# A change to a kernel

A Trainium2 kernel in raw Bass for eight cores. Each change is traced through the code before it is run; then its result is given, and at the end why.

## The inputs

From the reference program:

~~~python
kernel_name = 'mk_seq_postln_d1_jaxref_4096_dffe32'
def setup_inputs(seed: int = 0):
    np.random.seed(seed)
    _w = jnp.asarray
    def _L0_attn_setup():
        import jax, jax.numpy as jnp
        import numpy as np
        EMB_DIM = 4096
        N_HEADS = 32
        QKV_DIM = EMB_DIM // N_HEADS
        B, S = (4, 4096)
        key = jax.random.key(seed)
        ks = jax.random.split(key, 7)
        std = 1.0 / np.sqrt(EMB_DIM)
        x = jax.random.normal(ks[0], (B, S, EMB_DIM), dtype=jnp.float32)
        Wq = jax.random.normal(ks[1], (EMB_DIM, QKV_DIM, N_HEADS), dtype=jnp.float32) * std
        bq = jnp.zeros((QKV_DIM, N_HEADS), dtype=jnp.float32)
        Wk = jax.random.normal(ks[2], (EMB_DIM, QKV_DIM, 1), dtype=jnp.float32) * std
        bk = jnp.zeros((QKV_DIM, 1), dtype=jnp.float32)
        Wv = jax.random.normal(ks[3], (EMB_DIM, QKV_DIM, 1), dtype=jnp.float32) * std
        bv = jnp.zeros((QKV_DIM, 1), dtype=jnp.float32)
        return {'x': x, 'Wq': Wq, 'bq': bq, 'Wk': Wk, 'bk': bk, 'Wv': Wv, 'bv': bv}
    _L0_attn_in = _L0_attn_setup()
    def _L0_ffn_setup():
        import jax, jax.numpy as jnp
        import numpy as np
        SCALING = 32.0 / 16.0
        key = jax.random.key(seed)
        ks = jax.random.split(key, 7)
        B, T, D, O, R, E = (4, 2048, 4096, 4096, 16, 8)
        x = jax.random.normal(ks[0], (B, T, D), dtype=jnp.float32)
        base_W = jax.random.normal(ks[1], (O, D), dtype=jnp.float32) * D ** (-0.5)
        base_b = jax.random.normal(ks[2], (O,), dtype=jnp.float32) * 0.01
        router_W = jax.random.normal(ks[3], (2 * E - 1, D), dtype=jnp.float32) * D ** (-0.5)
        router_b = jax.random.normal(ks[4], (2 * E - 1,), dtype=jnp.float32) * 0.01
        A = jax.random.normal(ks[5], (E, R, D), dtype=jnp.float32) * D ** (-0.5)
        Bm = jax.random.normal(ks[6], (E, O, R), dtype=jnp.float32) * R ** (-0.5)
        assigned_idx = 0
        others = [i for i in range(E) if i != assigned_idx]
        expert_map = jnp.array([assigned_idx] * E + others, dtype=jnp.int32)
        return {'x': x, 'base_W': base_W, 'base_b': base_b, 'router_W': router_W, 'router_b': router_b, 'A': A, 'B': Bm, 'expert_map': expert_map}
    _L0_ffn_in = _L0_ffn_setup()
    _d = {
        "L0_attn_x": _L0_attn_in["x"],
        "L0_attn_Wq": _L0_attn_in["Wq"],
        "L0_attn_bq": _L0_attn_in["bq"],
        "L0_attn_Wk": _L0_attn_in["Wk"],
        "L0_attn_bk": _L0_attn_in["bk"],
        "L0_attn_Wv": _L0_attn_in["Wv"],
        "L0_attn_bv": _L0_attn_in["bv"],
        "L0_ffn_base_W": _L0_ffn_in["base_W"],
        "L0_ffn_base_b": _L0_ffn_in["base_b"],
        "L0_ffn_router_W": _L0_ffn_in["router_W"],
        "L0_ffn_router_b": _L0_ffn_in["router_b"],
        "L0_ffn_A": _L0_ffn_in["A"],
        "L0_ffn_B": _L0_ffn_in["B"],
        "L0_ffn_expert_map": _L0_ffn_in["expert_map"],
    }
    _x0 = _d["L0_attn_x"]
    _d["L0_attn_x"] = jax.random.normal(jax.random.fold_in(jax.random.key(seed), 1), (2, 8192, 4096), dtype=_x0.dtype)
    del _x0
    return _d
~~~

## The kernel

This version passes the check below. Parts that the changes do not touch are left out, as marked.

~~~python
from contextlib import ExitStack
import numpy as np
import ml_dtypes
import concourse.bass as bass
import concourse.mybir as mybir
from concourse.bass_utils import run_bass_kernel_spmd
F32 = mybir.dt.float32
BF16 = mybir.dt.bfloat16
I32 = mybir.dt.int32
AF = mybir.ActivationFunctionType
ALU = mybir.AluOpType
AX = mybir.AxisListType
NT = 2048
T = 16
NCH = 32
D = 4096
NHS = 16
HW = 256
SCALE_Q = 1.0 / float(np.sqrt(128.0))
EPS = 1e-5
NQP = 64
AHEAD = 7
SUMMED = 11
NSTEP = 8 * T
ZCOLS = 13 * HW
NJ = 6
def bf(a):
    return np.ascontiguousarray(a).astype(ml_dtypes.bfloat16)
class Sem:
    def __init__(self, nc, st, name):
        self.h = st.enter_context(nc.semaphore(name))
        self.n = 0
    def inc(self, instr, amount=1):
        instr.then_inc(self.h, amount)
        self.n += amount
        return self.n
class Ring:
    def __init__(self, nc, st, name, r):
        self.s = [Sem(nc, st, f"{name}{i}") for i in range(r)]
        self.r = r
        self.i = 0
    def issue(self, eng, out, in_):
        self.s[self.i % self.r].inc(eng.dma_start(out, in_), 16)
        self.i += 1
    def landed(self, eng, i):
        eng.wait_ge(self.s[i % self.r].h, 16 * (i // self.r + 1))
def ahead_order():
    order = [(0, 0), (0, 1), (1, 0), (1, 1)]
    for t in range(2, 12):
        order += [(0, t), (1, t)]
    assert len(order) == 24
    order += [(0, t) for t in range(12, 16)]
    order += [(1, t) for t in range(12, 16)]
    for h in range(2, AHEAD):
        order += [(h, t) for t in range(T)]
    return order
def gemm_mms(n):
    return 18 + n % 2
def beside_order():
    per = sum(gemm_mms(n) for n in range(NSTEP)) / NSTEP
    total = sum(gemm_mms(n) for n in range(NSTEP)) // NCH
    left = {h: list(range(T)) for h in range(AHEAD, 12)}
    order = []
    h = AHEAD
    for j in range(total):
        s0, s1 = j * NCH / per, (j + 1) * NCH / per
        raw = [t for t in left[h] if s1 <= 8 * (t + 1) + 1 and h < SUMMED]
        has = [t for t in left[h] if s0 >= 8 * (t + 1) + 6]
        t = max(raw) if raw else min(has)
        left[h].remove(t)
        order.append((h, t, not raw))
        if not left[h]:
            h += 1
    assert h == 11, h
    return order, left[11]
BESIDE, REST = beside_order()
JOBS = [("z", h, t, False) for h, t in ahead_order()]
NA = len(JOBS)
JOBS += [("z", h, t, o) for h, t, o in BESIDE]
NB = len(JOBS)
AFTER = [("z", 11, t, True) for t in REST[:4]]
AFTER += [("ar", None, 0, True), ("z", 11, REST[4], True), ("ar", None, 1, True),
          ("z", 11, REST[5], True), ("ar", None, 2, True), ("ar", None, 3, True)]
assert len(REST) == 6
for _t in range(T):
    AFTER.append(("d", 12, _t, True))
    if _t + 4 < T:
        AFTER.append(("ar", None, _t + 4, True))
JOBS += AFTER
NJOB = len(JOBS)
RAW = {(h, t): not o for kind, h, t, o in JOBS if kind == "z"}
FIRST, FINAL = {}, {}
RAWEND = {}
STORE = {}
BY_ACT, BY_DVE, BY_AR = {}, {}, {}
for _k, (_kind, _h, _t, _o) in enumerate(JOBS):
    if _h is not None:
        FIRST.setdefault(_h, _k)
        FINAL[_h] = _k
        STORE[_k] = len(STORE)
    if _kind == "z":
        BY_ACT[_k] = len(BY_ACT)
        if not _o:
            RAWEND[_t] = _k
    elif _kind == "d":
        BY_DVE[_k] = len(BY_DVE)
    else:
        BY_AR[_k] = len(BY_AR)
NSTORE = len(STORE)
SLOT = {h: h % 2 for h in range(14)}
SLOT[14], SLOT[15] = 2, 0
TURN = {}
for _h in range(NHS):
    TURN[_h] = sum(1 for g in range(_h) if SLOT[g] == SLOT[_h])
START = np.concatenate([[0], np.cumsum([gemm_mms(n) for n in range(NSTEP)])]).tolist()
def done_step(k):
    e = (k - NA + 1) * NCH
    return next(n for n in range(NSTEP) if START[n + 1] >= e)
W_BEFORE = {2: 2, 3: 7, 4: 20, 5: 32, 6: 45}
V_AFTER = {7: 0, 15: 1, 28: 2, 31: 3}
NZA = 8
W_TILE = {h: (done_step(FINAL[h - 2]) + 2) // 8 + 1 for h in (9, 10, 11, 12)}
assert max(W_TILE.values()) < T, W_TILE
SUM_AT = {9: W_TILE[9] + 1, 10: W_TILE[10] + 1}
def row_home(t):
    return t if t < 6 else t - 6
SLOTS_U = (4, 9, 14, 19, 24, 29)
SLOTS_V = (10, 21)
PER = [0, 0, 7, 7, 7] + [8] * 9 + [3, 0]
assert sum(PER) == NJ * T
ROWS_AFTER = {0: [3], 1: [4], 2: [5], 3: [6], 4: [7], 5: [8], 6: [9, 10], 7: [11], 8: [12],
              9: [13], 10: [14], 11: [15]}
def build_program():
    nc = bass.Bass("TRN2", target_bir_lowering=False, dynamic_dma_scratch_size=4096)
    def dram(name, shape, dt=F32, kind="ExternalInput"):
        return nc.dram_tensor(name, shape, dt, kind=kind).ap()
    xt_d = dram("xt", [T, 128, D])
    wq_d = dram("wq", [NCH, 128, D])
    wk_d = dram("wk", [128, NCH, 128])
    wv_d = dram("wv", [128, NCH, 128])
    bq_d = dram("bq", [128, 32])
    bk_d = dram("bk", [128])
    bv_d = dram("bv", [128])
    wt_d = dram("wt", [NHS, 128, NCH, HW])
    bb_d = dram("bb", [D])
    ar_d = dram("ar", [128, NCH, 143])
    rb_d = dram("rb", [15])
    bt_d = dram("bt", [128, D])
    em_d = dram("emap", [15], I32)
    y_d = dram("y", [NT, D], F32, "ExternalOutput")
    scr_b = dram("scr_b", [128], F32, "Internal")
    z_d = dram("z", [NT, ZCOLS], BF16, "Internal")
    p = np.arange(128)
    eye = np.eye(128, dtype=np.float32)
    id_h = nc.inline_tensor(bf(eye), "c_id")
    idf_h = nc.inline_tensor(eye, "c_idf")
    dm = (p[:, None] % 16 == np.arange(16)[None, :]).astype(np.float32)
    dmask_h = nc.inline_tensor(bf(np.repeat(dm, 128, axis=1)), "c_dmask")
    low = (p % 32 < 16).astype(np.float32)
    m4 = (p[:, None] % 4 == np.arange(4)[None, :]).astype(np.float32)
    sel_h = nc.inline_tensor(
        np.ascontiguousarray(np.concatenate([low[:, None], 1.0 - low[:, None], m4], axis=1)), "c_sel")
    io = np.repeat(np.arange(8, dtype=np.float32), 15)
    iota_h = nc.inline_tensor(bf(np.tile(io.reshape(1, 120), (128, 1))), "c_iota")
    st = ExitStack()
    with st:
        st.enter_context(nc.allow_low_precision(reason="sums in float32, rounded once as stored"))
        mk = lambda name: Sem(nc, st, name)
        base0 = ((nc.sbuf_base + 31) // 32) * 32
        top = nc.sbuf_usable_end
        mem = {}
        def place(at, *what):
            for name, n, dt in what:
                sz = n * (2 if dt is BF16 else 4)
                mem[name] = nc.alloc_sbuf_tensor_at(name, [128, n], dt, offset=at)
                at += (sz + 31) // 32 * 32
            assert at <= top, (what[-1][0], at, top)
            return at
        at = place(base0, ("xT", T * D, BF16))
        wat = at
        at = place(at, ("w0", NCH * HW, BF16), ("w1", NCH * HW, BF16))
        at = place(at, ("wr", SUMMED * HW, BF16), ("std", T, F32), ("ep2", T, F32),
                   ("bn2", T * 54, F32), ("mv2", 2 * T, F32), ("ln2", T, F32), ("rs2", T, F32), ("nmn", T, F32),
                   ("nm2", T, F32))
        regQ = at
        at = place(regQ, ("qk", T * 256, BF16))
        place(regQ, *[(f"wqs{i}", 2048, BF16) for i in range(4)])
        regT = at
        at = place(regT + 8192, ("wqk", NCH * 258, BF16), ("wv", NCH * 128, BF16),
                   ("biasqk", 256, F32))
        regV = at
        at = place(regV, ("vT", NT, BF16))
        place(at, *[(f"za{i}", HW, BF16) for i in range(NZA)])
        at = place(at, *[(f"zo{i}", HW, BF16) for i in range(4)])
        b1 = place(regT, ("qe0", 2048, BF16), ("qe1", 2048, BF16), ("p0", 2048, BF16),
                   ("p1", 2048, BF16), ("dmask", 2048, BF16), ("vm0", 512, BF16),
                   ("vm1", 512, BF16), ("e0", 128, F32), ("ou0", 128, F32))
        wvat = regT + 8192 + NCH * 258 * 2
        assert b1 <= wvat
        b1 = place(wvat, *[(f"km{i}{x}", 128, BF16) for i in range(2) for x in range(2)],
                   ("qm0", 128, BF16), ("qm1", 128, BF16), ("nm", 128, BF16),
                   ("nmsw", 128, BF16), ("tq0", 128, BF16), ("tq1", 128, BF16))
        after_attention = b1
        place(b1, ("t1q", 128, F32))
        b1 = place(b1, ("e1", 128, F32), ("ou1", 128, F32), ("rc", 64, F32))
        place(b1, ("dmask0", 2048, BF16))
        b1 = place(b1, ("sq", 2048, BF16))
        assert b1 <= wvat + NCH * 128 * 2
        b1 = place(b1, ("onef", 128, F32), ("oneb", 128, BF16), ("sxb", 128, F32))
        assert b1 <= regV, (b1, regV)
        place(at, ("sr0", 512, BF16), ("sr1", 512, BF16), ("idm", 128, BF16), ("idf", 128, F32),
              ("sel", 6, F32), ("sxn", T, F32), ("var1", T, F32), ("lnv", T, F32),
              ("rst", T, F32), ("epsc", 1, F32), ("bvc", 1, F32), ("bqc", 1, F32),
              ("bqs", 32, F32), ("kmx", 1, F32), ("kmn", 1, F32))
        c1 = place(regT, ("btb", D, BF16), ("bb8", D, BF16))
        regC = c1
        c1 = place(regC, ("arw", NCH * 143, BF16))
        c1 = place(c1, ("ars0", 143, F32), ("ars1", 143, F32), ("ars2", 143, F32))
        assert c1 <= after_attention, (c1, after_attention)
        c2 = place(regV, ("rbb", 15, F32), ("iota", 120, BF16), ("emi", 15, I32), ("emf", 15, F32),
                   ("oh", 120, F32),
                   ("lg0", 15, F32), ("lg1", 15, F32), ("nmx0", 1, F32), ("nmx1", 1, F32),
                   ("er0", 15, F32), ("er1", 15, F32), ("sme0", 1, F32), ("sme1", 1, F32),
                   ("rcp", 1, F32), ("m8", 8, F32), ("rest", 15, F32), ("ps", 15, F32),
                   ("w8x", 120, F32), ("w8", 8, F32), ("hb0", 128, BF16), ("hb1", 128, BF16))
        assert c2 <= regV + 2 * NT, (c2, regV)
        place(regC, ("w2", NCH * HW, BF16))
        f1 = regC + NCH * HW * 2
        place(f1, ("tm0", 512, F32), ("tm1", 512, F32), *[(f"yo{i}", 512, F32) for i in range(3)])
        w2at = regC
        w12n = (w2at - (wat + NCH * HW * 2)) // 2 + NCH * HW
        w12h = nc.alloc_sbuf_tensor_at("w12", [128, w12n], BF16, offset=wat + NCH * HW * 2)
        m = {k: v.ap() for k, v in mem.items()}
        rows = [nc.alloc_sbuf_tensor_at(f"row{t}", [128, D], BF16,
                                        offset=base0 + row_home(t) * D * 2).ap() for t in range(T)]
        y8 = [nc.alloc_sbuf_tensor_at(f"y8_{q}", [128, 512], F32,
                                      offset=base0 + 10 * D * 2 + q * 2048).ap() for q in range(8)]
        pS = [st.enter_context(nc.psum_tensor(f"pS{i}", [128, 1024], F32)).ap() for i in range(2)]
        pN = st.enter_context(nc.psum_tensor("pN", [128, 512], F32)).ap()
        pM = st.enter_context(nc.psum_tensor("pM", [128, 512], F32)).ap()
        pF = [st.enter_context(nc.psum_tensor(f"pF{i}", [128, 512], F32)).ap() for i in range(2)]
# ... lines 242 to 244 left out
        W = [m[f"w{i}"].rearrange("p (c n) -> p c n", c=NCH) for i in range(3)]
# ... lines 246 to 251 left out
        QE = [m["qe0"], m["qe1"]]
        PB = [m["p0"], m["p1"]]
        KM = [[m["km00"], m["km01"]], [m["km10"], m["km11"]]]
        QM = [m["qm0"], m["qm1"]]
        low_, high_ = m["sel"][:, 0:1], m["sel"][:, 1:2]
        m4_ = [m["sel"][:, 2 + j:3 + j] for j in range(4)]
        def oT(t):
            return qk[:, t, 0:128]
        def hwT(t):
            return qk[:, t, 128:256]
        def slab(h, lo, hi):
            if h in (13, 14):
                return bass.AP(w12h, (h - 13) * (w12n - NCH * HW) + lo * HW,
                               [[w12n, 128], [HW, hi - lo], [1, HW]])
            return W[SLOT[h]][:, lo:hi, :]
        def w12(c):
            return bass.AP(w12h, c * HW, [[w12n, 128], [w12n - NCH * HW, 2], [1, HW]])
# ... lines 269 to 278 left out
        s_bd = mk("s_bd")
        r_z = Ring(nc, st, "s_z", 4)
        r_za = Ring(nc, st, "s_za", NZA)
        s_q = mk("s_q"); s_qe = mk("s_qe"); s_vq = mk("s_vq"); s_ve = mk("s_ve")
        s_c2 = mk("s_c2"); s_pz = mk("s_pz")
# ... lines 284 to 290 left out
        s_hte = mk("s_hte")
        s_u = mk("s_u"); s_vv = mk("s_vv"); s_ue = mk("s_ue"); s_vve = mk("s_vve")
        s_c = mk("s_c"); s_ct = mk("s_ct"); s_ca = mk("s_ca")
        s_row = [[mk(f"s_row{t}_{i}") for i in range(2)] for t in range(6)]
        s_mv = mk("s_mv"); s_l2 = mk("s_l2"); s_r2 = mk("s_r2"); s_n2 = mk("s_n2")
        s_y = mk("s_y"); s_yv = mk("s_yv"); r_y = Ring(nc, st, "s_yd", 3); r_y8 = Ring(nc, st, "s_y8", 8)
        def w_landed(eng, h, j):
            eng.wait_ge(s_w[SLOT[h]][j].h, 16 * (TURN[h] + 1))
        def evicted(eng, k):
            if k in BY_ACT:
                eng.wait_ge(s_ge.h, BY_ACT[k] + 1)
            elif k in BY_DVE:
                eng.wait_ge(s_gd.h, BY_DVE[k] + 1)
            else:
                eng.wait_ge(s_ga.h, BY_AR[k] + 1)
        def corr_jobs(t):
            return range(sum(PER[:t]), sum(PER[:t + 1]))
        with nc.Block() as blk:
            @blk.gpsimd
            def _(g):
                def load_w(h):
                    s = SLOT[h]
                    if h >= 2 and h != 14:
                        before = [x for x in range(h) if SLOT[x] == s][-1]
                        g.wait_ge(s_g.h, FINAL[before] + 1)
                        if before < SUMMED:
                            g.wait_ge(s_wr.h, 4 * (before + 1))
                    for j in range(4):
                        s_w[s][j].inc(g.dma_start(slab(h, 8 * j, 8 * j + 8),
                                                  wt_d[h, :, 8 * j:8 * j + 8, :]), 16)
                for j in range(4):
                    s_x0[j].inc(g.dma_start(xT[:, 0, 8 * j:8 * j + 8, :],
                                            xt_d[0, :, 1024 * j:1024 * j + 1024]), 16)
                    s_w[0][j].inc(g.dma_start(W[0][:, 8 * j:8 * j + 8, :],
                                              wt_d[0, :, 8 * j:8 * j + 8, :]), 16)
                s_x[1].inc(g.dma_start(xT[:, 1, :, :], xt_d[1]), 16)
                load_w(1)
                for t in range(2, T):
                    s_x[t].inc(g.dma_start(xT[:, t, :, :], xt_d[t]), 16)
                    if t == 3:
                        for half in range(2):
                            cs = slice(16 * half, 16 * half + 16)
                            s_wv.inc(g.dma_start(wv[:, cs, :], wv_d[:, cs, :]), 16)
                for half in range(2):
                    cs = slice(16 * half, 16 * half + 16)
                    s_kv.inc(g.dma_start(wqk[:, cs, 128:256], wk_d[:, cs, :]), 16)
                s_one.inc(g.memset(wqk[:, :, 256:257], 1.0))
                for i in range(NQP):
                    for h in W_BEFORE:
                        if W_BEFORE[h] == i:
                            load_w(h)
                    if i >= 4:
                        g.wait_ge(s_wqr.h, i - 3)
                    c, half = i // 2, i % 2
                    r_wq.issue(g, m[f"wqs{i % 4}"], wq_d[c, :, half * 2048:half * 2048 + 2048])
                load_w(7)
                load_w(8)
                def km(a):
                    if a >= 2:
                        g.wait_ge(s_s.h, 8 * (a - 1))
                    k_ = qk[:, a, 128:256]
                    s_km.inc(g.tensor_scalar(out=KM[a % 2][0], in0=k_, scalar1=low_, scalar2=high_,
                                             op0=ALU.mult, op1=ALU.add))
                    s_km.inc(g.tensor_scalar(out=KM[a % 2][1], in0=k_, scalar1=high_, scalar2=low_,
                                             op0=ALU.mult, op1=ALU.add))
                g.wait_ge(s_ve.h, 4)
                g.wait_ge(s_id.h, 48)
                g.wait_ge(s_qe.h, 1)
                km(0)
                g.wait_ge(s_qe.h, T)
                s_pz.inc(g.memset(m["onef"], -1.0 / 128))
                s_pz.inc(g.memset(m["oneb"], 1.0))
                for i in range(2):
                    s_pz.inc(g.memset(m[f"vm{i}"], 0.0))
                g.wait_ge(s_pz.h, 4)
                for i in range(2):
                    dst = bass.AP(mem[f"vm{i}"], 16, [[512, 128], [132, 4], [32, 4], [1, 4]])
                    s_pz.inc(g.memset(dst, 1.0))
                g.wait_ge(s_pz.h, 6)
                def vm(H):
                    a, hf = H // 2, H % 2
                    if H >= 2:
                        g.wait_ge(s_nd.h, 4 * (H - 1))
                    dst = bass.AP(mem[f"vm{H % 2}"], 0, [[512, 128], [132, 4], [32, 4], [1, 4]])
                    src = vT[:, a * 128:a * 128 + 128].rearrange(
                        "p (g f s j) -> p f s g j", g=4, f=2, s=4)[:, hf]
                    s_vm.inc(g.tensor_copy(dst, src))
                vm(0)
                vm(1)
                for a in range(T):
                    for h in W_TILE:
                        if W_TILE[h] == a:
                            load_w(h)
                    if a + 1 < T:
                        km(a + 1)
                        vm(2 * a + 2)
                        vm(2 * a + 3)
                g.wait_ge(s_nd.h, NSTEP)
                for half in range(2):
                    cs = slice(16 * half, 16 * half + 16)
                    s_ar.inc(g.dma_start(arw[:, cs, :], ar_d[:, cs, :]), 16)
                s_bt.inc(g.dma_start(m["btb"], bt_d), 16)
                s_b8.inc(g.dma_start(m["bb8"], bb_d.unsqueeze(0).to_broadcast([128, D])), 16)
                load_w(13)
                g.wait_ge(s_ga.h, T)
                g.wait_ge(s_hw.h, T)
                load_w(14)
                load_w(15)
                for i in range(NJ * T):
                    t, j = i // NJ, i % NJ
                    if j == 0:
                        g.wait_ge(s_row[t % 6][0].h, 16 * (t // 6 + 1))
                    if j == 3:
                        g.wait_ge(s_row[t % 6][1].h, 16 * (t // 6 + 1))
                    g.wait_ge(s_ct.h, i + 1)
                    piece = rows[t][:, j * 512:j * 512 + 512]
                    s_ca.inc(g.tensor_tensor(piece, m[f"tm{i % 2}"], piece, ALU.add))
            @blk.sync
            def _(sy):
                s_id.inc(sy.dma_start(idm, id_h.ap()), 16)
                s_id.inc(sy.dma_start(idf, idf_h.ap()), 16)
                s_id.inc(sy.dma_start(m["sel"], sel_h.ap()), 16)
                s_bq.inc(sy.dma_start(m["bqs"], bq_d), 16)
                s_bv.inc(sy.dma_start(m["bvc"], bv_d.unsqueeze(1)), 16)
                sy.wait_ge(s_bqr.h, 1)
                s_scr.inc(sy.dma_start(scr_b.unsqueeze(1), m["bqc"]), 16)
                sy.wait_ge(s_scr.h, 16)
                s_bqk.inc(sy.dma_start(m["biasqk"][:, 0:128],
                                       scr_b.unsqueeze(0).to_broadcast([128, 128])), 16)
                s_bqk.inc(sy.dma_start(m["biasqk"][:, 128:256],
                                       bk_d.unsqueeze(0).to_broadcast([128, 128])), 16)
                def store_z(k):
                    kind, h, t, o = JOBS[k]
                    evicted(sy, k)
                    ring, zo = (r_za, f"za{k % NZA}") if k < NA else (r_z, f"zo{(STORE[k] - NA) % 4}")
                    ring.issue(sy, z_d[t * 128:t * 128 + 128, h * HW:h * HW + HW], m[zo])
                for k in range(NA):
                    store_z(k)
                    if k == NA - 20:
                        sy.wait_ge(s_ve.h, 4)
                        s_c2.inc(sy.dma_start(m["dmask0"], dmask_h.ap()), 16)
                sy.wait_ge(s_qe.h, T)
                s_c2.inc(sy.dma_start(m["dmask"], dmask_h.ap()), 16)
                for k in range(NA, NB - 6):
                    store_z(k)
                sy.wait_ge(s_vm.h, 2 * T)
                s_c3.inc(sy.dma_start(m["iota"], iota_h.ap()), 16)
                s_c3.inc(sy.dma_start(m["rbb"], rb_d.unsqueeze(0).to_broadcast([128, 15])), 16)
                s_c3.inc(sy.dma_start(m["emi"], em_d.unsqueeze(0).to_broadcast([128, 15])), 16)
                for k in range(NB - 6, NJOB):
                    if k in STORE:
                        store_z(k)
                for i in range(NA - NZA, NA):
                    r_za.landed(sy, i)
                for i in range(NSTORE - NA - 4, NSTORE - NA):
                    r_z.landed(sy, i)
                def load_row(t):
                    if t < 6:
                        sy.wait_ge(s_vv.h, t + 1)
                    elif t < 12:
                        sy.wait_ge(s_y.h, 8 * (t - 6) + 8)
                    else:
                        sy.wait_ge(s_vv.h, t - 5)
                    r = slice(t * 128, t * 128 + 128)
                    s_row[t % 6][0].inc(sy.dma_start(rows[t][:, 0:1536], z_d[r, 0:1536]), 16)
                    s_row[t % 6][1].inc(sy.dma_start(rows[t][:, 1536:ZCOLS], z_d[r, 1536:ZCOLS]), 16)
                def store_y(t):
                    for q in range(8):
                        dst = y_d[t * 128:t * 128 + 128, q * 512:q * 512 + 512]
                        if t < 12:
                            sy.wait_ge(s_y.h, 8 * t + q + 1)
                            r_y.issue(sy, dst, m[f"yo{(8 * t + q) % 3}"])
                        elif t < T - 1:
                            sy.wait_ge(s_y.h, 8 * t + q + 1)
                            r_y8.issue(sy, dst, y8[q])
                        else:
                            if q % 2 == 0:
                                sy.wait_ge(s_y.h, 8 * t + q // 2 + 1)
                            else:
                                sy.wait_ge(s_yv.h, q // 2 + 1)
                            r_y8.issue(sy, dst, y8[q])
                load_row(0)
                load_row(1)
                load_row(2)
                for t in range(T):
                    store_y(t)
                    for x in ROWS_AFTER.get(t, []):
                        load_row(x)
                for i in range(12 * 8 - 3, 12 * 8):
                    r_y.landed(sy, i)
                for i in range(3 * 8, 4 * 8):
                    r_y8.landed(sy, i)
            @blk.tensor
            def _(te):
                def mm(k, c):
                    kind, h, t, o = JOBS[k]
                    out = pF[k % 2]
                    if c == 0:
                        if k < 32 and t > 0:
                            te.wait_ge(s_x[t].h, 16)
                        if k >= 2:
                            evicted(te, k - 2)
                        if o:
                            te.wait_ge(s_fold.h, t + 1)
                        if kind == "ar" and t == 0:
                            te.wait_ge(s_ar.h, 32)
                    if k == 0 and c % 8 == 0:
                        te.wait_ge(s_x0[c // 8].h, 16)
                    if h is not None and k == FIRST[h]:
                        if c % 8 == 0:
                            w_landed(te, h, c // 8)
                        if c == 2 * h:
                            te.wait_ge(s_eye.h, h + 1)
                    if kind == "ar":
                        ins = te.matmul(out[:, 0:143], xT[:, t, c, :], arw[:, c, :],
                                        start=(c == 0), stop=(c == NCH - 1))
                        if c == NCH - 1:
                            s_g.inc(ins)
                        return
                    ins = te.matmul(out[:, 0:HW], xT[:, t, c, :], W[SLOT[h]][:, c, :],
                                    start=(c == 0), stop=(kind == "z" and c == NCH - 1))
                    if c < NCH - 1:
                        return
                    if kind == "d":
                        if t == 0:
                            te.wait_ge(s_bt.h, 16)
                        te.wait_ge(s_hte.h, t + 1)
                        ins = te.matmul(out[:, 0:HW], hwT(t), m["btb"][:, h * HW:h * HW + HW],
                                        start=False, stop=True)
                    s_g.inc(ins)
                def values(gq):
                    bank = pN if gq % 2 == 0 else pM
                    if gq == 0:
                        te.wait_ge(s_wv.h, 32)
                    if gq >= 2:
                        te.wait_ge(s_ve.h, gq - 1)
                    for c in range(NCH):
                        ins = te.matmul(bank.rearrange("p (t n) -> p t n", t=4), wv[:, c, :],
                                        xT[:, 4 * gq:4 * gq + 4, c, :],
                                        start=(c == 0), stop=(c == NCH - 1))
                    s_vq.inc(ins)
                for k in range(NA):
                    for c in range(NCH):
                        mm(k, c)
                    if k in V_AFTER:
                        values(V_AFTER[k])
                te.wait_ge(s_kv.h, 32)
                te.wait_ge(s_wqr.h, NQP)
                te.wait_ge(s_one.h, 1)
                for t in range(T):
                    if t >= 2:
                        te.wait_ge(s_qe.h, t - 1)
                    for c in range(NCH):
                        ins = te.matmul(pS[t % 2][:, 0:257], xT[:, t, c, :], wqk[:, c, 0:257],
                                        start=(c == 0), stop=(c == NCH - 1))
                    s_q.inc(ins)
                def scores(n):
                    a, hf, s = n // 8, (n // 4) % 2, n % 4
                    if s == 0:
                        te.wait_ge(s_km.h, 2 * a + 2)
                        te.wait_ge(s_qx.h, 2 * a + hf + 1)
                    if n >= 1:
                        te.wait_ge(s_ex.h, 2 * n)
                    else:
                        te.wait_ge(s_qe.h, T)
                    for g in range(4):
                        r = slice(32 * g, 32 * g + 32)
                        ins = te.matmul(pC[g], KM[a % 2][hf][r, :],
                                        QE[hf][r, s * 512:s * 512 + 512], start=True, stop=True)
                    s_s.inc(ins)
                def reduce_p(n):
                    H, s = n // 4, n % 4
                    te.wait_ge(s_ex.h, 2 * n + 2)
                    if s == 0:
                        te.wait_ge(s_vm.h, H + 1)
                        if H == 0:
                            te.wait_ge(s_pz.h, 6)
                            te.wait_ge(s_ve.h, 4)
                        else:
                            te.wait_ge(s_xt.h, H)
                    for g in range(4):
                        b = (s * 4 + g) * 32
                        ins = te.matmul(pN[32 * g:32 * g + 32, :], m[f"vm{H % 2}"][:, b:b + 32],
                                        PB[n % 2][:, g * 512:g * 512 + 512],
                                        start=(s == 0), stop=(s == 3))
                    s_nd.inc(ins)
                def turn_e(H):
                    te.wait_ge(s_xt.h, H + 1)
                    if H == 0:
                        te.wait_ge(s_id.h, 48)
                        te.wait_ge(s_ve.h, 4)
                    elif H % 2 == 0:
                        te.wait_ge(s_ot.h, H // 2)
                    elif H >= 3:
                        te.wait_ge(s_vs.h, H // 2)
                    else:
                        te.wait_ge(s_dv.h, 1)
                    s_tr.inc(te.transpose(pM[:, 0:128], m[f"e{H % 2}"], idf))
                def mean_o(a):
                    te.wait_ge(s_dv.h, 2 * a + 2)
                    te.wait_ge(s_sx.h, a + 1)
                    te.matmul(pM[:, 0:128], m["onef"], m[f"ou{a % 2}"], start=True, stop=False)
                    s_mn.inc(te.matmul(pM[:, 0:128], m["sxb"], idf, start=False, stop=True))
                def var_x(a, after):
                    te.wait_ge(s_sq.h, a + 1)
                    te.wait_ge(s_dv.h, after)
                    te.matmul(pM, m["oneb"], m["sr0"], start=True, stop=False)
                    s_vr.inc(te.matmul(pM, m["oneb"], m["sr1"], start=False, stop=True))
                def turn_h(t):
                    te.wait_ge(s_hw.h, t + 1)
                    if t >= 1:
                        te.wait_ge(s_hte.h, t)
                    else:
                        te.wait_ge(s_vs.h, T)
                    s_ht.inc(te.matmul(pM[:, 0:128], m[f"hb{t % 2}"], idm, start=True, stop=True))
                k, c = NA, 0
                for n in range(NSTEP):
                    a, i = n // 8, n % 8
# ... lines 609 to 646 left out
                def unit_u(t):
                    out = pF[t % 2]
                    if t < 2:
                        evicted(te, NJOB - 2 + t)
                        assert (NJOB - 2 + t) % 2 == t % 2
                    else:
                        te.wait_ge(s_ue.h, t - 1)
                    for c in range(NCH):
# ... lines 655 to 668 left out
                def unit_v(t):
                    out = pV[t % 2][:, 0:HW]
                    if t == 0:
                        te.wait_ge(s_xt.h, 2 * T)
                    elif t == 1:
                        te.wait_ge(s_hte.h, T)
                    else:
                        te.wait_ge(s_vve.h, t - 1)
                    for c in range(NCH):
# ... lines 678 to 683 left out
                        if t >= 2 and c in SLOTS_V:
                            slot(t, len(SLOTS_U) + SLOTS_V.index(c))
                    s_vv.inc(te.matmul(out, hwT(t), m["btb"][:, 15 * HW:16 * HW],
                                       start=False, stop=True))
                def corr(i):
                    t, j = i // NJ, i % NJ
                    bank = pC[i % 4]
                    if i >= 4:
                        te.wait_ge(s_ct.h, i - 3)
                    else:
                        te.wait_ge(s_ex.h, 2 * NSTEP)
                    raw = [x for x in range(2) if RAW[(2 * j + x, t)]]
                    parts = [(0, 2, bool(raw))] if len(raw) != 1 else \
                        [(1 - raw[0], 2 - raw[0], False), (raw[0], raw[0] + 1, True)]
                    for x0, x1, fix in parts:
                        here = bank[:, x0 * HW:x1 * HW]
                        cols = slice(j * 512 + x0 * HW, j * 512 + x1 * HW)
                        ins = te.matmul(here, hwT(t), m["btb"][:, cols], start=True, stop=not fix)
                        if fix:
                            ins = te.matmul(here, oT(t), WRt[:, cols], start=False, stop=True)
                    s_c.inc(ins)
                def slot(t, q):
                    todo = corr_jobs(t)
                    if q < len(todo):
                        corr(todo[q])
# ... lines 709 to 717 left out
            def _(sc):
                def evict_z(k):
                    sc.wait_ge(s_g.h, k + 1)
                    if k < NA:
                        zo = m[f"za{k % NZA}"]
                        if k >= NZA:
                            r_za.landed(sc, k - NZA)
                    else:
                        i = STORE[k] - NA
                        zo = m[f"zo{i % 4}"]
                        if i == 0:
                            for x in range(NA - NZA, NA):
                                r_za.landed(sc, x)
                        if i >= 4:
                            r_z.landed(sc, i - 4)
                    s_ge.inc(sc.activation(zo, pF[k % 2][:, 0:HW], AF.Copy))
                def evict_v(gq):
                    if gq == 0:
                        sc.wait_ge(s_bv.h, 16)
                    sc.wait_ge(s_vq.h, gq + 1)
                    bank = pN if gq % 2 == 0 else pM
                    s_ve.inc(sc.activation(vT[:, gq * 512:gq * 512 + 512], bank, AF.Identity,
                                           bias=m["bvc"]))
                for k in range(NA):
                    evict_z(k)
                    if k in V_AFTER:
                        evict_v(V_AFTER[k])
                def expo(n):
                    sc.wait_ge(s_s.h, n + 1)
                    if n >= 2:
                        sc.wait_ge(s_nd.h, n - 1)
                    for x in range(2):
                        s_ex.inc(sc.activation(PB[n % 2][:, x * 1024:x * 1024 + 1024], pS[x],
                                               AF.Exp, scale=SCALE_Q))
                def deviation(a):
                    sc.wait_ge(s_vs.h, a + 1)
                    s_lnv.inc(sc.activation(m["lnv"][:, a:a + 1], m["var1"][:, a:a + 1], AF.Ln,
                                            bias=m["epsc"], scale=1.0 / D))
                    sc.wait_ge(s_lnv.h, a + 1)
                    s_std.inc(sc.activation(m["std"][:, a:a + 1], m["lnv"][:, a:a + 1], AF.Exp,
                                            scale=0.5))
                    s_std.inc(sc.activation(m["rst"][:, a:a + 1], m["lnv"][:, a:a + 1], AF.Exp,
                                            scale=-0.5))
                k = NA
                for n in range(NSTEP):
                    a, i = n // 8, n % 8
# ... lines 764 to 770 left out
                def router_exp(t):
                    sc.wait_ge(s_nmx.h, t + 1)
                    s_er.inc(sc.activation(m[f"er{t % 2}"], m[f"lg{t % 2}"], AF.Exp,
                                           bias=m[f"nmx{t % 2}"], accum_out=m[f"sme{t % 2}"]))
                def copy_h(t):
                    sc.wait_ge(s_ht.h, t + 1)
                    s_hte.inc(sc.activation(hwT(t), pM[:, 0:128], AF.Copy))
# ... lines 778 to 790 left out
                for t in range(T):
# ... lines 792 to 801 left out
                    for q in range(8):
# ... lines 803 to 805 left out
                        if t < 12:
                            if i >= 3:
                                r_y.landed(sc, i - 3)
                            dst = m[f"yo{i % 3}"]
                        else:
                            if t == 12:
                                sc.wait_ge(s_vv.h, 12)
                            else:
                                r_y8.landed(sc, 8 * (t - 13) + q)
                            dst = y8[q]
                        s_y.inc(sc.activation(dst, rows[t][:, q * 512:q * 512 + 512], AF.Identity,
                                              bias=m["nm2"][:, t:t + 1],
                                              scale=m["rs2"][:, t:t + 1]))
            @blk.vector
            def _(v):
                def put(ins):
                    s_v.inc(ins)
                def own():
                    v.wait_ge(s_v.h, s_v.n)
                def eye(h):
                    w_landed(v, h, (2 * h) // 8)
                    if h == 0:
                        v.wait_ge(s_id.h, 48)
                    if h in (13, 14):
                        at_ = bass.AP(w12h, (h - 13) * (w12n - NCH * HW) + 2 * h * HW,
                                      [[w12n, 128], [HW + 128, 2], [1, 128]])
                    else:
                        at_ = bass.AP(mem[f"w{SLOT[h]}"], 2 * h * HW,
                                      [[NCH * HW, 128], [HW + 128, 2], [1, 128]])
                    s_eye.inc(v.tensor_tensor(at_, at_, idm.unsqueeze(1).to_broadcast([128, 2, 128]),
                                              ALU.add))
                def sum_w(h, j):
                    if j == 0:
                        v.wait_ge(s_eye.h, h + 1)
                        for q in range(4):
                            w_landed(v, h, q)
                    src = W[SLOT[h]][:, :, 64 * j:64 * j + 64].rearrange("p c n -> p n c")
                    s_wr.inc(v.reduce_sum(WRt[:, h * HW + 64 * j:h * HW + 64 * j + 64], src,
                                          axis=AX.X))
# ... lines 845 to 852 left out
                for i in range(NQP):
# ... lines 854 to 856 left out
                    c, half = i // 2, i % 2
                    r_wq.landed(v, i)
                    src = m[f"wqs{i % 4}"].rearrange("p (d h) -> p d h", h=32)
                    s_wqr.inc(v.reduce_sum(wqk[:, c, 64 * half:64 * half + 64], src, axis=AX.X))
# ... lines 861 to 883 left out
                def expand(a, hf):
                    own()
                    if a == 1 and hf == 0:
                        v.wait_ge(s_c2.h, 32)
                    if a >= 1:
                        v.wait_ge(s_s.h, 8 * (a - 1) + 4 * hf + 4)
                    s_qx.inc(v.tensor_tensor(
                        QE[hf].rearrange("p (j d) -> p j d", j=16),
                        QM[hf].unsqueeze(1).to_broadcast([128, 16, 128]),
                        m["dmask" if a else "dmask0"].rearrange("p (j d) -> p j d", j=16),
                        ALU.mult))
                v.wait_ge(s_bqk.h, 32)
# ... lines 896 to 917 left out
                v.wait_ge(s_qe.h, T)
                for i in range(NA - NZA, NA):
                    r_za.landed(v, i)
                def extract(H):
                    e = m[f"e{H % 2}"]
# ... lines 923 to 925 left out
                    for j in range(1, 4):
# ... lines 927 to 929 left out
                        if j < 3:
                            put(ins)
                        else:
                            s_xt.inc(ins)
                def div(H):
# ... lines 935 to 947 left out
                def finish_o(a):
                    v.wait_ge(s_mn.h, a + 1)
                    s_ot.inc(v.tensor_tensor(oT(a), m[f"ou{a % 2}"], pM[:, 0:128], ALU.add))
                def fold(a):
                    v.wait_ge(s_ot.h, a + 1)
                    v.wait_ge(s_g.h, RAWEND[a] + 1)
                    s_fold.inc(v.tensor_tensor(xT[:, a, :, :], xT[:, a, :, :],
                                               oT(a).unsqueeze(1).to_broadcast([128, NCH, 128]),
                                               ALU.add))
                def squares(a):
# ... lines 958 to 960 left out
                    for half in range(2):
# ... lines 962 to 973 left out
                        if half == 0:
                            put(ins)
                        else:
                            s_sq.inc(ins)
                    v.wait_ge(s_sq.h, a + 1)
                def variance(a):
                    v.wait_ge(s_vr.h, a + 1)
                    own()
                    s_vs.inc(v.scalar_tensor_tensor(
                        m["sq"][:, 0:512].rearrange("p (c n) -> p c n", c=4),
                        pM.rearrange("p (c n) -> p c n", c=4), 1.0,
                        idm.unsqueeze(1).to_broadcast([128, 4, 128]), ALU.mult, ALU.mult,
                        accum_out=m["var1"][:, a:a + 1]))
                    v.wait_ge(s_vs.h, a + 1)
                    put(v.tensor_scalar(out=m["ep2"][:, a:a + 1], in0=m["var1"][:, a:a + 1],
                                        scalar1=EPS / D, scalar2=EPS * EPS, op0=ALU.mult,
                                        op1=ALU.add))
# ... lines 991 to 1062 left out
                def evict_d(k):
                    kind, h, t, o = JOBS[k]
                    i = STORE[k] - NA
                    v.wait_ge(s_g.h, k + 1)
                    r_z.landed(v, i - 4)
                    if t == 0:
                        v.wait_ge(s_b8.h, 16)
# ... lines 1070 to 1092 left out
                for k in range(NB, NJOB):
                    kind, h, t, o = JOBS[k]
                    if kind == "ar":
# ... lines 1096 to 1099 left out
                        if t == T - 1:
                            gate_b(t)
                    elif kind == "d":
                        evict_d(k)
                    if k == NB + 5:
# ... lines 1105 to 1107 left out
                def norm(t):
                    own()
                    s_mv.inc(v.bn_aggr(m["mv2"][:, 2 * t:2 * t + 2], bn2[:, t, :]))
                    v.wait_ge(s_mv.h, 2 * t + 1)
                    s_mv.inc(v.tensor_scalar(out=m["nmn"][:, t:t + 1], in0=m["mv2"][:, 2 * t:2 * t + 1],
                                             scalar1=-1.0, scalar2=None, op0=ALU.mult))
                def corr_a(i):
                    t, j = i // NJ, i % NJ
                    v.wait_ge(s_c.h, i + 1)
                    if i >= 2:
                        v.wait_ge(s_ca.h, i - 1)
                    s_ct.inc(v.scalar_tensor_tensor(m[f"tm{i % 2}"], m["bb8"][:, j * 512:j * 512 + 512],
                                                    m["std"][:, t:t + 1], pC[i % 4],
                                                    ALU.mult, ALU.add))
                def corr_b(i):
                    t, j = i // NJ, i % NJ
                    v.wait_ge(s_ca.h, i + 1)
                    put(v.bn_stats(bn2[:, t, 6 * j:6 * j + 6], rows[t][:, j * 512:j * 512 + 512]))
                def end_u(t):
                    v.wait_ge(s_u.h, t + 1)
                    dst = rows[t][:, 13 * HW:15 * HW]
                    s_ue.inc(v.scalar_tensor_tensor(dst, m["bb8"][:, 13 * HW:15 * HW],
                                                    m["std"][:, t:t + 1], pF[t % 2],
                                                    ALU.mult, ALU.add))
                    v.wait_ge(s_ue.h, t + 1)
                    put(v.bn_stats(bn2[:, t, 42:48], dst))
                def end_v(t):
                    v.wait_ge(s_vv.h, t + 1)
                    dst = rows[t][:, 15 * HW:16 * HW]
                    s_vve.inc(v.scalar_tensor_tensor(dst, m["bb8"][:, 15 * HW:16 * HW],
                                                     m["std"][:, t:t + 1], pV[t % 2][:, 0:HW],
                                                     ALU.mult, ALU.add))
                    v.wait_ge(s_vve.h, t + 1)
                    put(v.bn_stats(bn2[:, t, 48:54], dst))
                def home_free(t):
                    if t < 6:
                        v.wait_ge(s_vv.h, t + 1)
                    elif t < 12:
                        v.wait_ge(s_y.h, 8 * (t - 6) + 8)
                    else:
                        v.wait_ge(s_vv.h, t - 5)
                eye(14)
                eye(15)
# ... lines 1151 to 1183 left out
                for q in range(1, 8, 2):
                    r_y8.landed(v, 8 * 2 + q)
                    s_yv.inc(v.tensor_scalar(out=y8[q], in0=rows[T - 1][:, q * 512:q * 512 + 512],
                                             scalar1=m["rs2"][:, T - 1:T],
                                             scalar2=m["nm2"][:, T - 1:T],
# ... lines 1189 to 1215 left out
def kernel(**inputs):
    x, shared = _stage(inputs)
    nc = build_program()
    in_maps = []
    for c in range(8):
        xc = x[c * NT:(c + 1) * NT]
        xt = np.ascontiguousarray(xc.reshape(T, 128, 32, 128).transpose(0, 3, 2, 1))
        in_maps.append(dict(shared, xt=xt.reshape(T, 128, D)))
    res = run_bass_kernel_spmd(nc, in_maps, core_ids=list(range(8)))
    out = np.concatenate([np.asarray(res.results[c]["y"]) for c in range(8)], axis=0)
    out = out.reshape(16384, 32, 128).transpose(0, 2, 1)
    return np.ascontiguousarray(out).reshape(2, 8192, D).astype(np.float32)
~~~

## The check

Each version is built for the chip and then run in the instruction-level simulator with its race detector on. The run must end, and the outputs must be finite and agree with the reference within bounds. A version can fail by a data race, a semaphore race, a deadlock, NaN or inf, wrong values, a read of memory that it has not written, or a refusal by the build. The simulator fills memory that was never written with NaN and refuses most reads of bytes that still belong to an earlier tile.

## Change 1, to the kernel above

~~~diff
--- before.py
+++ after.py
@@ -396,8 +396,26 @@
                 g.wait_ge(s_hw.h, T)
                 load_w(14)
                 load_w(15)
+                def load_row(t):
+                    if t < 6:
+                        g.wait_ge(s_vv.h, t + 1)
+                    elif t < 12:
+                        g.wait_ge(s_y.h, 8 * (t - 6) + 8)
+                    else:
+                        g.wait_ge(s_vv.h, t - 5)
+                    r = slice(t * 128, t * 128 + 128)
+                    s_row[t % 6][0].inc(g.dma_start(rows[t][:, 0:1536], z_d[r, 0:1536]), 16)
+                    s_row[t % 6][1].inc(g.dma_start(rows[t][:, 1536:ZCOLS], z_d[r, 1536:ZCOLS]), 16)
+                for i in range(NSTORE - NA - 4, NSTORE - NA):
+                    r_z.landed(g, i)
+                for i in range(NA - NZA, NA):
+                    r_za.landed(g, i)
+                load_row(0)
+                load_row(1)
                 for i in range(NJ * T):
                     t, j = i // NJ, i % NJ
+                    if j == 2 and t + 2 < T:
+                        load_row(t + 2)
                     if j == 0:
                         g.wait_ge(s_row[t % 6][0].h, 16 * (t // 6 + 1))
                     if j == 3:
@@ -444,16 +462,6 @@
                     r_za.landed(sy, i)
                 for i in range(NSTORE - NA - 4, NSTORE - NA):
                     r_z.landed(sy, i)
-                def load_row(t):
-                    if t < 6:
-                        sy.wait_ge(s_vv.h, t + 1)
-                    elif t < 12:
-                        sy.wait_ge(s_y.h, 8 * (t - 6) + 8)
-                    else:
-                        sy.wait_ge(s_vv.h, t - 5)
-                    r = slice(t * 128, t * 128 + 128)
-                    s_row[t % 6][0].inc(sy.dma_start(rows[t][:, 0:1536], z_d[r, 0:1536]), 16)
-                    s_row[t % 6][1].inc(sy.dma_start(rows[t][:, 1536:ZCOLS], z_d[r, 1536:ZCOLS]), 16)
                 def store_y(t):
                     for q in range(8):
                         dst = y_d[t * 128:t * 128 + 128, q * 512:q * 512 + 512]
@@ -469,13 +477,8 @@
                             else:
                                 sy.wait_ge(s_yv.h, q // 2 + 1)
                             r_y8.issue(sy, dst, y8[q])
-                load_row(0)
-                load_row(1)
-                load_row(2)
                 for t in range(T):
                     store_y(t)
-                    for x in ROWS_AFTER.get(t, []):
-                        load_row(x)
                 for i in range(12 * 8 - 3, 12 * 8):
                     r_y.landed(sy, i)
                 for i in range(3 * 8, 4 * 8):
~~~

### Trace

1. The diff, hunk by hunk.
 - Hunk 1, gpsimd: `load_row` is defined here with `g.wait_ge`. The stream then waits for the last stores of `r_z` and `r_za`, issues `load_row(0)` and `load_row(1)`, and inside the `NJ * T` loop issues `load_row(t + 2)` at `j == 2`. It touches `rows[t]`, `z_d`, `s_row`, `s_vv`, `s_y`.
 - Hunk 2, sync: `load_row` is removed. Its ring waits remain there.
 - Hunk 3, sync: `load_row(0..2)` and the `ROWS_AFTER` loads are removed. `store_y` stays.

2. Legality and space. Both sides of the DMA are BF16 (`z_d` is BF16, `rows` are BF16), with 128 partitions and contiguous pieces of 1536 and 1792 columns. The Trainium skill's DMA page lets the GpSimd queue issue plain copies. No buffer is added. This closes.

3. Is `z_d` complete before it is read from the new queue? Every store goes through `r_za` (first `NA`) or `r_z` (the rest). The new waits cover indices `NA - 8 .. NA - 1` over 8 semaphores and `NSTORE - NA - 4 .. NSTORE - NA - 1` over 4 semaphores, so each semaphore is awaited at its final multiple of 16. An earlier store on the same semaphore is also counted in that value. The order is by full completion, not by queue. `r_z.landed(g, i)` and `r_za.landed(g, i)` close it.

4. Do the ring waits block gpsimd for ever? The stores depend on `s_ge` and `s_gd`, which depend on the jobs of slots up to `h = 12`. The gpsimd work those jobs need (`load_w` up to 12, `btb`, `bb8` and `arw` among it) stands earlier in the stream. `load_w(14)` and `load_w(15)` wait only for jobs 11 and 12, as before. This closes.

5. Home buffers. `row_home` gives homes 0..5 for t = 0..5, again 0..5 for t = 6..11, and 6..9 for t = 12..15. The guards are copied unchanged: `s_vv >= t + 1` frees xT tile t, `s_y >= 8 * (t - 6) + 8` frees the previous row, and `s_vv >= t - 5` frees tile t − 6 (t = 12 needs 7, tile 6). The y8 buffers lie on tiles 10 and 11, outside these homes. No new overwrite appears.

6. `s_row` counts. Load t and load t + 6 share a semaphore pair. Load 6 is issued inside row 4, after gpsimd itself has waited `s_row[0][0] >= 16` and `s_row[0][1] >= 16` in row 0. So increments for one load are complete before the next begins. Gpsimd's own waits are met in order. This closes for the printed waits.

7. A new property: gpsimd is in order, so the guard inside `load_row(t + 2)` now stands in front of piece `i = 6t + 2`, which produces `s_ca`. Can the guard depend on that `s_ca`? The printed chain is:
 - PE, `corr(i)`: `te.wait_ge(s_ct.h, i - 3)`.
 - Vector, `corr_a(i)`: `if i >= 2: v.wait_ge(s_ca.h, i - 1)`, then increments `s_ct`.
 - gpsimd, piece i: `g.wait_ge(s_ct.h, i + 1)`, then increments `s_ca`.
 - PE, `unit_v(t)`: calls `slot` inside the c loop and increments `s_vv` after the loop.
 While gpsimd is held before piece `6t + 2`, `s_ca` stops at `6t + 2`, `corr_a` can run to index `6t + 3`, `s_ct` stops at `6t + 4`, and PE can issue `corr` up to index `6t + 7`.

8. PE's demand. `PER = [0, 0, 7, 7, 7, 8, ...]`, so `corr_jobs(2)` is 0..6, `corr_jobs(3)` is 7..13, `corr_jobs(4)` is 14..20, and `corr_jobs(5)` is 21..28. With 6 entries in `SLOTS_U`, q = 6 is the first of `SLOTS_V`, at c = 10 of `unit_v`.

9. First trips.
 - `load_row(0)` and `load_row(1)` need `s_vv >= 1` and `>= 2`. `corr_jobs(0)` and `corr_jobs(1)` are empty, so PE reaches both increments without a gpsimd piece.
 - t = 0, piece 2: `load_row(2)` needs `s_vv >= 3`, the end of `unit_v(2)`. That needs `corr` up to 6, and the limit is 7. It passes.
 - t = 1, piece 8: `load_row(3)` needs `s_vv >= 4`. That needs `corr` up to 13, and the limit is 13. In detail, `corr(13)` waits `s_ct >= 10`, `corr_a(9)` waits `s_ca >= 8`, and pieces 0..7 are before the guard. It passes with nothing to spare.

10. t = 2, piece 14: `load_row(4)` takes the branch `t < 6` and waits `s_vv >= 5`, the increment at the end of `unit_v(4)`. Before that increment PE meets, at c = 10, `slot(4, 6)`, which is `corr(20)`, since `todo = range(14, 21)` has 7 entries. The limit is 12 + 7 = 19. In detail:
 - `corr(20)` waits `s_ct >= 17`.
 - The 17th increment of `s_ct` needs `corr_a` with an index of at least 16, which waits `s_ca >= 15`.
 - `s_ca = 15` needs piece 14, which stands behind `load_row(4)` on gpsimd.
 - `load_row(4)` waits for `s_vv = 5`, which stands behind `corr(20)` on PE.
 The cycle is closed.

11. Could an unseen line break it? Parts of `unit_v` and the Vector main loop are left out. The printed call `if t >= 2 and c in SLOTS_V: slot(...)`, the printed `s_vv.inc` after the loop and the printed waits suffice. Whatever order Vector takes, 17 distinct `corr_a` calls include one with index 16 or more. Gpsimd is the only printed producer of `s_ca`, and PE of `s_vv`.

12. Why the earlier form escaped: `load_row(4)` waited on the sync queue, and gpsimd met row 4 only at piece 24. At piece 14 it needed only row 2, so `s_ca` kept moving while `unit_v(4)` ran.

13. Remaining places. Sync now has only `store_y`, which waits for `s_y` of rows that will not all be made. Later guards at t = 4..9 wait for `s_y` of row t − 4 and would be separate from this cycle, but the run does not get there. No unordered access was found before the stall.

14. Weighing: the orderings of memory and semaphores hold at the places traced. The wait cycle at piece 14 follows from counts alone, so it occurs on every schedule. The forecast is a hang, with PE at `corr(20)`, Vector at `corr_a(16)` and gpsimd at `load_row(4)`.

Verdict before the run: it deadlocks (chance of passing: 3 in 100).

### Result

The version deadlocked.

~~~text
DeadlockException: Deadlock detected!
simulate(): machine quiescent with 5 timeline(s) still parked — deadlock:
  Core 0: PE waits for DVE, DVE waits for PL, PL waits for PE.
  Core 0: PE is stuck at I-11874 (EventSemaphore, just before kernel.py:704): s_ct (Sem204) is 16 and must be >= 17. DVE I-16527 (TensorScalarPtr, kernel.py:1122) would add 1, but comes 4 instructions after I-16523, where DVE is stuck; 79 more instructions would add to it.
  Core 0: DVE is stuck at I-16523 (EventSemaphore, just before kernel.py:1128): s_ca (Sem205) is 14 and must be >= 15. PL I-604 (TensorTensor, kernel.py:425) would add 1, but comes 4 instructions after I-600, where PL is stuck; 81 more instructions would add to it.
  Core 0: PL is stuck at I-600 (EventSemaphore, just before kernel.py:407): s_vv (Sem200) is 4 and must be >= 5. PE I-11898 (Matmult, kernel.py:689) would add 1, but comes 24 instructions after I-11874, where PE is stuck; 11 more instructions would add to it.
  Core 0: SP is stuck at I-1307 (EventSemaphore, just before kernel.py:43): s_y (Sem222) is 16 and must be >= 17. ACT I-14158 (Activation, kernel.py:819) would add 1, but comes 8 instructions after I-14150, where ACT is stuck; 107 more instructions would add to it.
  Core 0: ACT is stuck at I-14150 (EventSemaphore, just before kernel.py:796): s_mv (Sem218) is 4 and must be >= 6. DVE I-16541 (BNStatsAggregate, kernel.py:1113) would add 1, but comes 18 instructions after I-16523, where DVE is stuck; 27 more instructions would add to it.
~~~

## Trying a fix

Step 10 found it. PE's s_ct 16 of 17 is corr(20); PL's s_vv 4 of 5 is load_row(4) before piece 14. DVE's s_ca 14 of 15 matches corr_b(14), ahead of corr_a(16). load_row(5) at piece 20 is also early: limit 25, need 28. Guards must move later.

~~~diff
--- before.py
+++ after.py
@@ -415,6 +415,10 @@
                 for i in range(NJ * T):
                     t, j = i // NJ, i % NJ
-                    if j == 2 and t + 2 < T:
-                        load_row(t + 2)
+                    early = {2: 2, 9: 3, 16: 4, 24: 5}
+                    if i in early:
+                        load_row(early[i])
+                    if j == 0 and t >= 4:
+                        for x in ROWS_AFTER.get(t - 1, []):
+                            load_row(x)
                     if j == 0:
                         g.wait_ge(s_row[t % 6][0].h, 16 * (t // 6 + 1))
~~~

A guard before piece p admits corr up to p + 5. Pieces 2, 9, 16, 24 give 7, 14, 21, 29 against needs 6, 13, 20, 28. Rows 6 to 15 load at piece 24 or later, after the same row as before the change, and after gpsimd's waits on their shared s_row pair. The risk is an unprinted Vector wait for a row: too late a load could close another cycle, though the chosen pieces precede the earliest such demand that the passing order allows. Chance of passing: 87 in 100.

The patched version passed the check.

The run confirms that both cycles are gone; it was not made on a chip. The patch cures the fault with no added wait and keeps the loads on gpsimd, but gives up the fixed lead: rows 3, 4 and 5 load one, two and four pieces later. Rows 6 to 15 load two to eight pieces earlier, which the cause did not need and no run tested alone. The forecast's "earliest such demand" rests on left-out Vector lines.

## Why change 1 failed

The deciding rule is that a guard ahead of a piece must be satisfied by `corr` jobs that PE can still issue while that piece is withheld. It follows from the printed waits of `corr`, `corr_a` and the piece loop.

A chip would hang too: the waits can never be satisfied, a cause of hangs that the Trainium skill's page on debugging hangs names.

The trace in hindsight. The forecast was right, by the right cause; steps 7 to 10 decided it. Step 14 is false in "Vector at `corr_a(16)`": Vector stopped in `corr_b(14)`, a wait that step 7 left out of the chain; it needs the same count of `s_ca`, so the limits do not change. Step 4 is false in "`load_w(14)` and `load_w(15)` wait only for jobs 11 and 12": `load_w(13)` waits for `FINAL[11]`, `load_w(15)` for `FINAL[12]`, and `load_w(14)` skips that wait because of `h != 14`, standing behind `s_ga >= T` and `s_hw >= T`. The outcome is unaffected. Step 13 skipped the guard at t = 3, the second cycle, which the patched version removes as well. Step 11 argued without the left-out Vector lines; the result bears out that they do not break the cycle.

To carry over. When a load with its guard moves into an in-order stream that also feeds a bounded pipeline, count how far the other engines can run while that guard holds, and compare it with the last job needed before the guard's increment, for every trip.
